# A change to a kernel

A Trainium2 kernel in raw Bass. Each change is traced through the code before it is run; then its result is given, and at the end why.

## The inputs

From the reference program:

~~~python
kernel_name = 'mk_gnn_preln_d2_gnn_r8_7c23f2'
~~~

The reference program's inputs, by name, type and shape:

~~~text
x: float32 [1250, 512]
src: int32 [20000]
dst: int32 [20000]
edge_attr_64: float32 [20000, 64]
L0_gnn_eps: float32 []
L0_gnn_W1: float32 [512, 1024]
L0_gnn_b1: float32 [1024]
L0_gnn_g1: float32 [1024]
L0_gnn_be1: float32 [1024]
L0_gnn_W2: float32 [1024, 512]
L0_gnn_b2: float32 [512]
L0_gnn_g2: float32 [512]
L0_gnn_be2: float32 [512]
L1_gnn_W1: float32 [1088, 512]
L1_gnn_b1: float32 [512]
L1_gnn_W2: float32 [512, 512]
L1_gnn_b2: float32 [512]
L1_gnn_W3: float32 [1024, 512]
L1_gnn_b3: float32 [512]
L1_gnn_W4: float32 [512, 512]
L1_gnn_b4: float32 [512]
L1_gnn_gamma: float32 [512]
L1_gnn_beta: float32 [512]
~~~

## The kernel

This version passes the check below. Parts that the changes do not touch are left out, as marked.

~~~python
from contextlib import ExitStack
import concourse.bass as bass
from concourse import mybir
ALU = mybir.AluOpType
ACT = mybir.ActivationFunctionType
F32 = mybir.dt.float32
F32R = mybir.dt.float32r
F16 = mybir.dt.float16
I16 = mybir.dt.int16
I32 = mybir.dt.int32
AX = mybir.AxisListType
P = 128
NODES, DIM, HID0, EDGE_DIM = 1250, 512, 1024, 64
EDGES = 20000
NT = -(-NODES // P)
NP = NT * P
# ... lines 17 to 20 left out
TILES = -(-EDGES // (GROUP * RING * P)) * GROUP * RING
GROUPS = TILES // GROUP
PAIRS = TILES // 2
# ... lines 24 to 38 left out
SLOT = 3
ASLOT = 3
# ... lines 41 to 54 left out
IDLE_SUMS, IDLE_AG = (2, 9, 0), 8
PW = 2 * P
EDGE_PAIRS = -(-EDGES // PW)
LAST = (EDGE_PAIRS - 1) // 2
EDGE_TILES = -(-EDGES // P)
# ... lines 60 to 66 stand in the diff
assert NODES <= NW <= NP
LN_EPS = BN_EPS = 1e-5
Z_MAX = 20.0
SQ_SCALE = 2.0 ** 33
SQ_BACK = 2.0 ** -66
# ... lines 72 to 80 left out
def gnn_kernel(nc, x, src_cols, dst_cols, dst_rows, edge_attr_t, eps, cols, rows, w01, w02,
               w1, w2, w3, w4, out):
    ctx = ExitStack()
    with ctx:
        place = [nc.sbuf_base + (-nc.sbuf_base) % 64]
        def sb(name, shape, dt=F32, at=None):
            size = 2 if dt in (F16, I16) else 4
            for n in shape[1:]:
                size *= n
            if at is None:
                at = place[0]
                place[0] += size + (-size) % 32
            return nc.alloc_sbuf_tensor_at(name, shape, dt, offset=at), at + size + (-size) % 32
        X, _ = sb("x_nodes", [P, NT, DIM])
        h_at = place[0]
        H, agg_at = sb("h_nodes", [P, NT, DIM])
        AGG, _ = sb("agg_nodes", [P, NT, DIM])
        t1_at = place[0]
        T1, _ = sb("act_t", [P, KD, NP])
        h1t_at = place[0]
        H1T, _ = sb("hidden_t", [P, KH, NP])
        wa_at = place[0]
# ... lines 103 to 106 left out
        W2_HI, _ = sb("w2_hi", [P, KD, DIM], F32R)
        W2_LO, _ = sb("w2_lo", [P, KD, DIM], F32R)
        WE_HI, _ = sb("we_hi", [P, DIM], F32R)
        WE_LO, w2_end = sb("we_lo", [P, DIM], F32R)
        b2_at = place[0]
        B2_R, _ = sb("b2_parts", [P, DIM], F32R)
        ONES_R, _ = sb("ones", [P, P], F32R)
        rows_at = place[0]
        ROWS, _ = sb("rows", [P, 5, DIM])
        IDENT, _ = sb("ident", [P, P])
        SRC, _ = sb("src", [P, TILES], I32)
        DST, _ = sb("dst", [P, TILES], I32)
        REL_G, _ = sb("dst_in_group", [P, TILES])
        FROM_LOW, _ = sb("from_low", [P, GROUPS])
        BELOW_LOW, _ = sb("below_low", [P, GROUPS])
        RANGE, _ = sb("tile_range", [1, R_WORDS * GROUPS], I32)
        MIN_ROW, _ = sb("lowest_row", [1, HALVES * GROUPS], I32)
        ANY, _ = sb("any_more", [1, 2 * HALVES + 1], I32)
        ONEHOT, _ = sb("onehot", [P, 2, 2, P], F32R)
        XHOT_R, _ = sb("onehot_extra_r", [P, 2, P], F32R)
        COLS, _ = sb("cols", [P, NCOLS])
        STATS, _ = sb("stats", [P, NT, 12])
        BSTATS, _ = sb("bn_stats", [P, KH, 6 * BLOCKS])
        MV, _ = sb("bn_mean_var", [P, KH, 2])
        LN_MV, _ = sb("ln_mean_var", [P, NT, 2])
        NBIAS, _ = sb("ln_bias", [P, NT])
        RSTD, _ = sb("rstd", [P, NT])
        TMP, _ = sb("tmp", [P, 5, NT])
        SCALE, _ = sb("bn_scale", [P, KH])
        SHIFT, _ = sb("bn_shift", [P, KH])
        EPS1, _ = sb("eps1", [P, 1])
        CONST, _ = sb("consts", [P, 2])
        PLACE, _ = sb("partition", [P, 1])
        iota_at = place[0]
        IOTA, _ = sb("iota", [P, NP])
# ... lines 142 to 149 stand in the diff
        DST_G, at = sb("dst_groups", [GROUPS, GROUP * P], I32, at=t1_at)
        RNG_G, at = sb("range_groups", [GROUPS, R_WORDS], I32, at=at)
        LOW2, at = sb("lowest_of_half", [GROUPS, HALVES], at=at)
        SPREAD, at = sb("lowest_on_diagonal", [GROUPS, GROUPS, HALVES], at=at)
        HIGH2, at = sb("highest_of_half", [GROUPS, HALVES], at=at)
        SPAN, at = sb("span", [GROUPS, HALVES], at=at)
        PASSED, at = sb("stretches_passed", [GROUPS, HALVES, MORE_MAX], at=at)
        NEG_DW, at = sb("minus_stretches", [P, MORE_MAX + 1], at=at)
# ... lines 158 to 162 left out
        NEG_TILE, at = sb("minus_tiles", [GROUPS, NT - 1], at=at)
        TILES_BELOW, at = sb("tiles_below", [GROUPS, 2, NT - 1], at=at)
        LOWS, at = sb("lowest_of_all", [GROUPS, HALVES * GROUPS], at=at)
        NEAR, at = sb("lowest_near", [GROUPS, 2, HALVES, HALVES * GROUPS], at=at)
        REACHED, at = sb("reached_by", [GROUPS, HALVES], at=at)
        RANGES_I, at = sb("ranges_int", [P, GROUPS, R_WORDS], I32, at=at)
        RANGES, at = sb("ranges", [P, GROUPS, R_WORDS], at=at)
        WINDOW, at = sb("in_window", [P, GROUPS], at=at)
        DSTF, at = sb("dst_f", [P, TILES], at=at)
        NEXT_G, at = sb("in_next_g", [P, TILES], at=at)
        SRC_I, at = sb("src_parts_int", [P, 2, TILES], I32, at=at)
        SRC_F, at = sb("src_parts", [P, 2, TILES], at=at)
        KEY, at = sb("key", [P, TILES], at=at)
        NEG_KEY, at = sb("minus_key", [P, TILES], at=at)
        NEG_LO, at = sb("minus_src_low", [P, TILES], at=at)
        WIDE_KEY, at = sb("wide_key", [P, TILES], at=at)
        REL_MIN, at = sb("dst_from_lowest", [P, TILES], at=at)
        assert at <= h1t_at
        LO_F, HI_F = SRC_F[:, 0, :], SRC_F[:, 1, :]
        COUNTS, at = sb("edge_counts", [P, NT, AW], I16, at=h1t_at)
        A_LO, at = sb("diagonal_lo", [P, ASLOT, P], F32R, at=at)
        LEFT_MAX, at = sb("left_max", [P, NT], at=at)
        FLAG, at = sb("row_has_left", [P, NT], F32R, at=at)
        AHEAD, at = sb("rows_ahead", [P, NT], F32R, at=at)
        SPARE_ROW, at = sb("spare_row", [P, NT], at=at)
        BELOW, at = sb("below", [P, P], F32R, at=at)
        assert at <= h1t_at + 4 * KH * NP
        KHOT, at = sb("key_onehot", [P, SLOT, MADE, KEYS], F16, at=wa_at)
        SHOT, at = sb("src_onehot", [P, SLOT, MADE, P], F16, at=at)
        ABS_D, at = sb("distances", [P, 2, KEYS + P], F16, at=at)
        HOTS_A, at = sb("both_onehots", [P, SLOT, KEYS + P], F16, at=at)
        XKHOT, at = sb("key_onehot_extra", [P, 2, KEYS], F16, at=at)
        XSHOT, at = sb("src_onehot_extra", [P, 2, P], F16, at=at)
        IOTA_H, at = sb("iota_half", [P, KEYS], F16, at=at)
        IOTA_K, at = sb("iota_wide_key", [P, NT, DW], at=at)
        assert at <= w2_end
        LEFT_I, _ = sb("digits_left_int", [P, NT, NP], I16, at=wa_at)
        LEFT, at = sb("digits_left", [P, NT, NP], F16, at=wa_at)
        SPARE_HOT, at = sb("spare_onehot", [P, NT, P], F32R, at=at)
        SPARE_HOT_H, at = sb("spare_onehot_half", [P, NT, P], F16, at=at)
        assert at <= w2_end
        A_HI, at = sb("counts_hi", [P, ASLOT, NP], F32R, at=wb_at)
        DIAG, at = sb("counts_diagonal", [P, 2, P], at=at)
        assert at <= w2_at
        H0_HI, _ = sb("h0_hi", [P, NT, DIM], F32R, at=agg_at)
        H0_LO, _ = sb("h0_lo", [P, NT, DIM], F32R, at=h_at)
        W2_RAW, WE_RAW = AGG[:, 0:KD, :], AGG[:, KD, :]
        W01_LO, _ = sb("w01_lo", [P, KD, HID0], F32R, at=wa_at)
        W01_HI, at = sb("w01_hi", [P, KD, HID0], F32R, at=w2_at)
        assert at <= w2_end
        W02_LO, _ = sb("w02_lo", [P, KH, DIM], F32R, at=wb_at)
        W02_HI, at = sb("w02_hi", [P, KH, DIM], F32R, at=agg_at)
        assert at <= t1_at
        Z0_HI, _ = sb("z0_t_hi", [P, KD, NP], F32R, at=t1_at)
# ... lines 217 to 220 left out
        H1_LO, _ = sb("hidden_lo", [P, KH, NP], F32R, at=h1t_at)
# ... lines 222 to 226 left out
        HT_HI, _ = sb("h_t_hi", [P, KD, NP], F32R, at=t1_at)
        HT_LO, _ = sb("h_t_lo", [P, KD, NP], F32R, at=h1t_at + 4 * KD * NP)
        W1_LO, _ = sb("w1_lo", [P, 2 * KD, DIM], F32R, at=wa_at)
        W1_HI, _ = sb("w1_hi", [P, 2 * KD, DIM], F32R, at=wb_at)
        PST, _ = sb("p_stage", [P, NT, DIM], at=h1t_at)
        EA, at = sb("mish1_work", [P, KD, PW], at=t1_at)
        EB, at = sb("mish2_work", [P, 2, DIM], at=at)
        HF, at = sb("h_full", [P, KD, PW], at=at)
        MSG, at = sb("message", [P, 2, DIM], at=at)
        MSG_HI, at = sb("message_hi", [P, 2, DIM], F32R, at=at)
        assert at <= h1t_at
        GP, at = sb("gather_pq", [P, 2 * SLOTS, DIM], at=h1t_at)
        AT_R, at = sb("edge_attr_parts", [P, SLOTS, PW], F32R, at=at)
        assert at <= h1t_at + 4 * KD * NP
        H_HI, at = sb("h_hi", [P, 2, KD, PW], F32R, at=h1t_at + 4 * KD * NP)
        H_LO, at = sb("h_lo", [P, 2, KD, PW], F32R, at=at)
        MSG_LO, at = sb("message_lo", [P, 2, DIM], F32R, at=at)
        assert at <= h1t_at + 4 * KH * NP
        EARLY_A, at = sb("mish1_work_early", [P, KD, PW], at=agg_at)
        EARLY_F, at = sb("h_full_early", [P, KD, PW], at=at)
        EARLY_HI, at = sb("h_hi_early", [P, KD, PW], F32R, at=at)
        EARLY_LO, at = sb("h_lo_early", [P, KD, PW], F32R, at=at)
# ... lines 249 to 259 left out
        AG_HI, _ = sb("agg_t_hi", [P, KD, NP], F32R, at=h1t_at + 4 * KD * NP)
        AG_LO, at = sb("agg_t_lo", [P, KD, NP], F32R, at=w2_at)
# ... lines 262 to 276 left out
        def u_part(b, o, n=1):
            first = KD * b + o
            return (UP_0, UP_1, UP_2)[first // 6][:, first % 6:first % 6 + n, :]
        BANKS = ctx.enter_context(nc.psum_tensor("banks", [P, 8, 512], F32))
        Z1, SEG, Z2 = BANKS[:, 0:2, :], BANKS[:, 2:4, :], BANKS[:, 4:8, :]
        TR = BANKS[:, 0:4, :]
        Z1v = Z1[:, :, :].rearrange("p b (c e) -> p (b c) e", c=2)
        FINAL_SEG = BANKS[:, 0, :]
        FINAL_WORK, FINAL_MSG = EA[:, 0:2, :], HF[:, 0:2, :]
# ... lines 286 to 292 stand in the diff
        idx_in, small_in, w01_in, w02_in = (sem(n) for n in ("idx_in", "small_in", "w01_in", "w02_in"))
        x_in = [sem(f"x_in{g}") for g in range(LG)]
        split_in, w1_in, w3a_in, w3_in, w4_in = (sem(n) for n in ("split_in", "w1_in", "w3a_in", "w3_in", "w4_in"))
        w3a_hi, w3a_lo, up_moved, rows_used = (sem(n) for n in ("w3a_hi_made", "w3a_lo_made", "up_moved", "rows_used"))
        low_spread, low_sent, any_made, counts_zero = (sem(n) for n in
            ("low_spread", "low_sent", "any_made", "counts_zero"))
        range_out, range_in, ranges_in, range_ready, extremes_made, table_made, table_summed = (sem(n) for n in
            ("range_out", "range_in", "ranges_in", "range_ready", "extremes_made", "table_made", "table_summed"))
        pool_const, dve_const, dve_chain = (sem(n) for n in ("pool_const", "dve_const", "dve_chain"))
        var_ready, std_ready, h_ready = (sem(n) for n in ("var_ready", "std_ready", "h_ready"))
        src_ready, key_ready, src_hot, key_hot, hot_act, distance_made = (sem(n) for n in
            ("src_ready", "key_ready", "src_hot", "key_hot", "hot_act", "distance_made"))
        counted, counts_added, x_added, h0_hi, h0_lo = (sem(n) for n in
            ("counted", "counts_added", "x_added", "h0_hi", "h0_lo"))
        diag_made, a_raw, a_hi, a_lo, z0_part, spare_flags, spare_hot, spare_sent, dve_spare = (sem(n) for n in
            ("diagonal_made", "a_raw_hi_made", "a_hi_made", "a_lo_made", "z0_part", "spare_flags", "spare_hot", "spare_sent", "dve_spare"))
        norm_done, scale_ready, drow_in, r2_moved, rows_in = (sem(n) for n in
            ("norm_done", "scale_ready", "drow_in", "r2_moved", "rows_in"))
        gat1 = [sem(f"gathered1_{j}") for j in range(SLOTS)]
        hot_ready, seg_done, agg_done = sem("hot_ready"), sem("seg_done"), sem("agg_done")
        last_hots = sem("last_hots")
        xhot_ready, xseg_done, xagg_done = sem("xhot_ready"), sem("xseg_done"), sem("xagg_done")
        tr_done = sem("tr_done")
        w3_hi, w3_lo, ag_hi, ag_lo = (sem(n) for n in
            ("w3_hi_made", "w3_lo_made", "ag_hi_made", "ag_lo_made"))
        mm_done, mm_moved = sem("mm_done"), sem("mm_moved")
        bn_ready, bn_applied = sem("bn_ready"), sem("bn_applied")
        w01_hi, w01_lo, w02_hi, w02_lo, w1_hi, w1_lo = (sem(n) for n in
            ("w01_hi_made", "w01_lo_made", "w02_hi_made", "w02_lo_made", "w1_hi_made", "w1_lo_made"))
# ... lines 322 to 329 stand in the diff
            ("z1_done", "a_exp", "a_sq", "a_ln", "a_r", "h_hi", "h_lo"))
        h_full = [sem(f"h_full_{h}") for h in range(2)]
        z2_done, b2_in, b2_first, b2_second = (sem(n) for n in ("z2_done", "b2_row_in", "b2_in_first_tile", "b2_in_second_tile"))
        b_exp, b_sq, b_ln, b_r, msg_full, msg_hi, msg_lo = (sem(n) for n in
            ("b_exp", "b_sq", "b_ln", "b_r", "msg_full", "msg_hi", "msg_lo"))
        u_bias, u_exp, u_cut, u_sq, u_ln, u_r, u_ready = (sem(n) for n in
            ("u_bias", "u_exp", "u_cut", "u_sq", "u_ln", "u_r", "u_ready"))
        w4_hi, w4_lo, u_hi, u_lo = (sem(n) for n in ("w4_hi_made", "w4_lo_made", "u_hi_made", "u_lo_made"))
        y_done, y_moved, gamma_done, log_var, rstd_ready = (sem(n) for n in
            ("y_done", "y_moved", "gamma_done", "log_var", "rstd_ready"))
        y_mean, y_shift, y_gamma = (sem(n) for n in ("y_mean_negated", "y_shift_made", "y_times_gamma"))
        out_ready, out_last, out_stored = (sem(n) for n in ("out_ready", "out_last", "out_stored"))
        block = ctx.enter_context(nc.Block())
        def range_words(row, word, n):
            return RANGE[0:1, bass.ds(R_WORDS * row + word, n)]
        def live(s):
            return not isinstance(s, int) or 0 <= s < EDGE_PAIRS
        def tiles(s):
            return min(2, EDGE_TILES - 2 * s) if isinstance(s, int) else 2
# ... lines 349 to 352 left out
        def after(s, first):
            return not isinstance(s, int) or s >= first
# ... lines 355 to 382 left out
        def _(sp):
# ... lines 384 to 387 left out
                sp.dma_start(X[:, a:b, :], x[a * P:b * P, :].rearrange("(t p) d -> p t d", p=P)).then_inc(x_in[g], 16)
            sp.dma_start(COLS[:, :], cols).then_inc(small_in, 16)
            sp.dma_start(EPS1[:, :], eps.partition_broadcast(P)).then_inc(small_in, 16)
            sp.wait_ge(range_ready, 1)
            sp.dma_start(r_tab[:, :], RNG_G[:, :]).then_inc(range_out, 16)
# ... lines 393 to 426 stand in the diff
            for half in range(2):
                sp.dma_start(WE_RAW[EDGE_DIM * half:EDGE_DIM * (half + 1), :], w1[2 * DIM:, :]).then_inc(split_in, 16)
            for nt in range(NT):
                sp.wait_ge(mm_moved, FREE + MM_PQ + nt + 1)
# ... lines 431 to 440 stand in the diff
                sp.wait_ge(q_moved, nt + 1)
                sp.dma_start(q_tab[nt * P:(nt + 1) * P, :], AGG[:, nt, :]).then_inc(q_stored, 16)
            def further_attributes(s, j):
                sp.wait_ge(z1_done, s - SLOTS + 1)
                attributes(s, j)
            sp.wait_ge(mm_done, MM_U)
            with sp.Fori(1, 1 + KD) as i:
                for j in range(SLOTS):
                    further_attributes(SLOTS * i + j, j)
                sp.dma_start(WB[:, bass.ds(i - 1, 1), :].rearrange("p o n -> p (o n)"),
                             w3[bass.ds(DIM + (i - 1) * P, P), :]).then_inc(w3_in, 16)
            with sp.Fori(1 + KD, EDGE_PAIRS // SLOTS) as i:
                for j in range(SLOTS):
                    further_attributes(SLOTS * i + j, j)
            for s in range(EDGE_PAIRS // SLOTS * SLOTS, EDGE_PAIRS):
                further_attributes(s, s % SLOTS)
# ... lines 457 to 467 left out
        def _(pool):
# ... lines 469 to 492 left out
            def table(ins):
                steps[0] += 1
                ins.then_inc(table_made, 1)
            def lowest_and_highest():
                pool.wait_ge(extremes_made, 2)
                table(nc.gpsimd.tensor_copy(RNG_G[:, R_MIN:R_MIN + HALVES], LOW2[:, :]))
                table(nc.gpsimd.tensor_scalar(ENDS[:, 0:1], LOW2[:, 0:1], LOW2[:, 1:2], None, ALU.min))
                table(nc.gpsimd.tensor_scalar(ENDS[:, 1:2], HIGH2[:, 0:1], HIGH2[:, 1:2], None, ALU.max))
                table(nc.gpsimd.tensor_tensor(SPAN[:, :], HIGH2[:, :], LOW2[:, :], ALU.subtract))
                pairs = [GROUPS, HALVES, HALVES * GROUPS]
                table(nc.gpsimd.tensor_tensor(NEAR[:, 0, :, :], LOWS[:, :].rearrange("g (o k) -> g o k", o=1).broadcast_to(pairs),
                                              LOW2[:, :].rearrange("g (h o) -> g h o", o=1).broadcast_to(pairs), ALU.subtract))
            def stretches():
                pool.wait_ge(table_made, steps[0])
                table(nc.gpsimd.tensor_tensor(WIDTH[:, :], ENDS[:, 1:2], ENDS[:, 0:1], ALU.subtract))
                for h in range(HALVES):
                    table(nc.gpsimd.tensor_scalar(PASSED[:, h, :], NEG_DW[0:GROUPS, 1:MORE_MAX + 1], SPAN[:, h:h + 1], 0.0, ALU.add, ALU.is_ge))
                for k in range(2):
                    table(nc.gpsimd.tensor_scalar(TILES_BELOW[:, k, :], NEG_TILE[:, :], ENDS[:, k:k + 1], 0.0, ALU.add, ALU.is_ge))
                table(nc.gpsimd.tensor_scalar(NEAR[:, 1, :, :], NEAR[:, 0, :, :], 0.0, None, ALU.is_le))
            def first_tiles():
                pool.wait_ge(table_made, steps[0])
                table(nc.gpsimd.tensor_scalar(MULTI[:, :], WIDTH[:, :], float(P), None, ALU.is_ge))
                table(nc.gpsimd.tensor_scalar(ONE_TILE[:, :], WIDTH[:, :], float(P), None, ALU.is_lt))
                table(nc.gpsimd.tensor_scalar(NEXT[:, :], ENDS[:, 0:1], float((NT - 1) * P), None, ALU.is_lt))
                table(nc.gpsimd.tensor_scalar(NEAR[:, 0, :, :], NEAR[:, 0, :, :], -float(DW), None, ALU.is_gt))
            def further_tiles():
                pool.wait_ge(table_made, steps[0])
                table(nc.gpsimd.tensor_scalar(NEXT[:, :], NEXT[:, :], 2.0, -1.0, ALU.mult, ALU.add))
                table(nc.gpsimd.tensor_tensor(NEAR[:, 0, :, :], NEAR[:, 0, :, :], NEAR[:, 1, :, :], ALU.mult))
                assert steps[0] == TABLES_SUMMED, steps
            def ranges_of_groups():
                pool.wait_ge(table_summed, 3)
                table(nc.gpsimd.tensor_copy(RNG_G[:, R_LOW:R_LOW + 1], TILE_OF[:, 0:1]))
                table(nc.gpsimd.tensor_tensor(EXTRA[:, :], TILE_OF[:, 1:2], TILE_OF[:, 0:1], ALU.subtract))
                table(nc.gpsimd.tensor_scalar(WRAP[:, :], TILE_OF[:, 0:1], -float(P), ENDS[:, 0:1], ALU.mult, ALU.add))
                table(nc.gpsimd.tensor_scalar(RNG_G[:, R_NEXT:R_NEXT + 1], NEXT[:, :], TILE_OF[:, 0:1], None, ALU.add))
                table(nc.gpsimd.tensor_copy(RNG_G[:, R_MORE:R_MORE + HALVES], SPAN[:, :]))
                table(nc.gpsimd.tensor_scalar(RNG_G[:, R_MANY:R_MANY + HALVES], REACHED[:, :], float(MANY), None, ALU.is_gt))
            def tables_ready():
                pool.wait_ge(table_made, steps[0])
                table(nc.gpsimd.tensor_scalar(RNG_G[:, R_EXTRA:R_EXTRA + 1], EXTRA[:, :], MULTI[:, :], None, ALU.mult))
                table(nc.gpsimd.tensor_scalar(RNG_G[:, R_WRAP:R_WRAP + 1], WRAP[:, :], ONE_TILE[:, :], None, ALU.mult))
# ... lines 536 to 542 left out
            for n in range(GROUPS):
# ... lines 544 to 550 left out
                if n == TABLES_AT + 2 * TABLES_STEP:
                    first_tiles()
                if n == TABLES_AT + 3 * TABLES_STEP:
                    further_tiles()
                if n == SUMS_AT + SLOT + 1:
# ... lines 556 to 561 stand in the diff
                for nt in range(NT):
                    if done:
# ... lines 564 to 569 stand in the diff
                nc.gpsimd.tensor_copy(W02_HI[:, k, :], WB[:, k, :]).then_inc(w02_hi, 1)
            for k in range(KH):
# ... lines 572 to 587 stand in the diff
                nc.gpsimd.tensor_tensor(W1_LO[:, k, :], WA[:, k, :], W1_HI[:, k, :].bitcast(F32), ALU.subtract).then_inc(w1_lo, 1)
            pool.wait_ge(idx_in, 32)
            def gather_p(s):
                j = s % SLOTS
                if s >= SLOTS:
                    pool.wait_ge(z1_done, s - SLOTS + 1)
                for k in range(tiles(s)):
                    nc.gpsimd.indirect_dma_start(
                        GP[:, 2 * j + k, :], None, p_tab[:, :],
                        bass.IndirectOffsetOnAxis(ap=SRC[:, 2 * s + k:2 * s + k + 1], axis=0)).then_inc(gat1[j], 16)
            def gather_q(s):
                j = s % SLOTS
                pool.wait_ge(gat1[j], 64 * (s // SLOTS) + 16 * tiles(s))
                for k in range(tiles(s)):
                    nc.gpsimd.indirect_dma_start(
                        GP[:, 2 * j + k, :], None, q_tab[:, :],
                        bass.IndirectOffsetOnAxis(ap=DST[:, 2 * s + k:2 * s + k + 1], axis=0),
                        compute_op=ALU.add).then_inc(gat1[j], 16)
            pool.wait_ge(p_stored, TABLE_STORED)
            for s in range(SLOTS):
# ... lines 608 to 611 left out
            for k in range(KD):
                pool.wait_ge(w3a_hi, k + 1)
                nc.gpsimd.tensor_tensor(W3A_LO[:, k, :], WA[:, k, :], W3A_HI[:, k, :].bitcast(F32), ALU.subtract).then_inc(w3a_lo, 1)
            pool.wait_ge(q_stored, TABLE_STORED)
            for s in range(SLOTS - 1):
                gather_q(s)
            def w3_piece(n):
                return slice(None), n * W3_PIECE // DIM, slice(n * W3_PIECE % DIM, n * W3_PIECE % DIM + W3_PIECE)
# ... lines 620 to 623 left out
            def w3_low(n):
                at = w3_piece(n)
                pool.wait_ge(w3_hi, n + 1)
                nc.gpsimd.tensor_tensor(W3B_LO[at[0], at[1], at[2]], WB[at[0], at[1], at[2]],
                                        W3B_HI[at[0], at[1], at[2]].bitcast(F32), ALU.subtract).then_inc(w3_lo, 1)
            for s in range(SLOTS, EDGE_PAIRS):
                gather_p(s)
                gather_q(s - 1)
                if s == SLOTS + 1:
# ... lines 633 to 650 left out
            for k in range(KD):
                nc.gpsimd.tensor_tensor(W4_LO[:, k, :], W4[:, k, :], W4_HI[:, k, :].bitcast(F32), ALU.subtract).then_inc(w4_lo, 1)
            def u_high(n):
                b, q = n // UPAIRS, n % UPAIRS
                at = (slice(2 * q, 2 * q + 2), slice(b * BW, (b + 1) * BW))
# ... lines 656 to 668 left out
        def _(pe):
            extras = pe.alloc_register("pe_extras")
            pe.reg_mov(extras, 1)
            more = pe.alloc_register("pe_more")
# ... lines 673 to 682 left out
            def extra_tiles(more_tiles, bank, hots, rows):
                with pe.If(more_tiles > 0):
                    with pe.Fori(0, more_tiles) as _:
# ... lines 686 to 688 left out
                        segment_sum(bank, hots, rows).then_inc(xseg_done, 1)
# ... lines 690 to 697 left out
            def count_group(n, g):
# ... lines 699 to 710 left out
                count_edges(2 * g if joined else 2 * g + 1, (SHOT[:, g, 2, :], HOTS_A[:, g, KEYS:]),
                            (KHOT[:, g, 2, :], HOTS_A[:, g, 0:KEYS]), first=not joined).then_inc(counted, 1)
# ... lines 713 to 728 left out
            with pe.If(any_more > 0):
# ... lines 730 to 736 left out
                for c in range(NT):
                    first, last = c == 0, c == NT - 1
# ... lines 739 to 759 left out
            for w, parts in enumerate(Z0_PARTS):
                for c in range(NT):
# ... lines 762 to 764 left out
                    high, low = A_HI[:, m % ASLOT, :], A_LO[:, m % ASLOT, :]
# ... lines 766 to 776 left out
                    for part in order:
                        if w == 1 and c == 0 and part[1] in (3, 4):
                            pe.wait_ge(z0_lo, part[1] - 2)
# ... lines 780 to 810 left out
            def product_t(base, weights, acts, kn, on, ready, count, between=None):
# ... lines 812 to 818 left out
                for k in range(kn):
                    pe.wait_ge(ready, count(k))
# ... lines 821 to 874 left out
            def z1(s, slot, gathered, loaded):
                pe.wait_ge(gat1[slot], gathered)
                for b in range(2):
                    if after(s, 1):
                        pe.wait_ge(h_full[b], s)
                    for c in (2 * b, 2 * b + 1):
                        for k in range(tiles(s)):
                            pe.matmul(Z1v[:, c, k * P:(k + 1) * P], GP[:, 2 * slot + k, c * P:(c + 1) * P],
                                      IDENT[:, :], is_transpose=True, skip_group_check=True,
                                      start=(c == 2 * b and k == 0), stop=False)
                    if b == 0:
                        pe.wait_ge(attr_in[slot], loaded)
                    for c in (2 * b, 2 * b + 1):
                        for w in (WE_HI, WE_LO):
                            mm = pe.matmul(Z1v[:, c, 0:P * tiles(s)], w[:, c * P:(c + 1) * P], AT_R[:, slot, 0:P * tiles(s)],
                                           skip_group_check=True, start=False, stop=(w is WE_LO and c == 2 * b + 1))
                mm.then_inc(z1_done, 1)
            def z2(s, j, k):
                at, e = Z2[:, 2 * j + k, :], slice(k * P, (k + 1) * P)
# ... lines 894 to 908 left out
                if k == tiles(s) - 1:
                    mm.then_inc(z2_done, 1)
            MSG_ROWS = [m[:, k, :] for k in range(2) for m in (MSG_HI, MSG_LO)]
            FINAL_ROWS = [m.rearrange("p c e -> p (c e)") for m in (FINAL_HI, FINAL_LO)]
            def segment1(s, j, last):
# ... lines 914 to 920 left out
                bank, rows = (FINAL_SEG, FINAL_ROWS) if final else (SEG[:, 0, :], MSG_ROWS)
                for n, row in enumerate(rows):
                    hot = FINAL_HOT if final else ONEHOT[:, j, n // 2, :]
                    mm = pe.matmul(bank, hot, row, start=(j == 0 and n == 0), stop=(last and n == len(rows) - 1))
                mm.then_inc(seg_done, 1)
            def extras1(more_tiles, s):
                final = isinstance(s, int) and s == FINAL
                extra_tiles(more_tiles, SEG[:, 1, :], [XHOT_R[:, k, :] for k in range(tiles(s)) for _ in range(2)],
                            FINAL_ROWS if final else MSG_ROWS)
            def edge_step(s, slot, gathered, loaded, group):
                j = slot % 2
                if live(s - 4):
                    more_tiles = load_extra(group)
                if live(s):
                    z1(s, slot, gathered, loaded)
                if live(s - 2) and tiles(s - 2) == 2:
                    z2(s - 2, j, 1)
                if live(s - 4):
                    segment1(s - 4, j, j == 1 or isinstance(s, int) and s - 4 == EDGE_PAIRS - 1)
                if live(s - 1):
                    z2(s - 1, 1 - j, 0)
                if live(s - 4):
                    extras1(more_tiles, s - 4)
            pe.wait_ge(w3a_lo, KD)
            pe.wait_ge(mm_moved, FREE + MM_PQ + NT)
            for b in range(BLOCKS):
                for o in range(KD):
                    n = KD * b + o
                    if n == 2:
                        pe.wait_ge(q_moved, NT)
                    if n >= 4:
                        pe.wait_ge(up_moved, n - 3)
# ... lines 953 to 967 stand in the diff
            pe.wait_ge(agg_done, SUMS1 + EDGE_GROUPS)
            def y_product(nt):
                if nt >= 4:
                    pe.wait_ge(y_moved, nt - 3)
                nodes = slice(nt * P, min((nt + 1) * P, NW))
# ... lines 973 to 1004 left out
        def _(act):
            def move_hi_node(target, nt, base, done, scale=1.0):
                act.wait_ge(tr_done, base + nt + 1)
                nc.scalar.mul(target[:, :, nt * P:(nt + 1) * P],
                              TR[:, (base + nt) % 4, :].rearrange("p (c e) -> p c e", c=KD), scale).then_inc(done, 1)
# ... lines 1010 to 1066 left out
            def counts_high(m):
# ... lines 1068 to 1070 left out
                for first, end in ((512, NP), (0, 512)) if m == 0 else ((0, NP),):
                    nc.scalar.copy(A_HI[:, m % ASLOT, first:end], COUNTS[:, c, first:end]).then_inc(a_raw, 1)
# ... lines 1073 to 1149 left out
            def exp1(s):
# ... lines 1151 to 1153 left out
                nc.scalar.activation(z1_work(s)[:, :, 0:P * tiles(s)], Z1v[:, :, 0:P * tiles(s)], ACT.Exp).then_inc(a_exp, 1)
            def sq1(s):
                act.wait_ge(a_exp, s + 1)
                nc.scalar.activation(z1_work(s)[:, :, 0:P * tiles(s)], z1_work(s)[:, :, 0:P * tiles(s)], ACT.Square, bias=SQ_SCALE, scale=SQ_SCALE).then_inc(a_sq, 1)
            def log1(s):
                act.wait_ge(a_sq, s + 1)
                nc.scalar.activation(z1_work(s)[:, :, 0:P * tiles(s)], z1_work(s)[:, :, 0:P * tiles(s)], ACT.Ln, bias=1.0, scale=SQ_BACK).then_inc(a_ln, 1)
            def inv1(s):
                act.wait_ge(a_ln, s + 1)
                nc.scalar.activation(z1_work(s)[:, :, 0:P * tiles(s)], z1_work(s)[:, :, 0:P * tiles(s)], ACT.Exp, scale=-1.0).then_inc(a_r, 1)
# ... lines 1164 to 1182 left out
            def b2_second_tile(s, j):
                nc.scalar.copy(Z2[:, 2 * j + 1, :], B2_ROW[:, 0, :]).then_inc(b2_second, 1)
            def edge_step(s, j):
                if live(s):
                    exp1(s)
                    sq1(s)
                    log1(s)
                if live(s - 2):
                    exp2(s - 2, j)
                if live(s):
                    inv1(s)
                if live(s - 2):
                    sq2(s - 2)
                if after(s, 3) and live(s - 1) and tiles(s - 1) == 2:
                    b2_second_tile(s - 1, 1 - j)
                if live(s - 2):
                    log2(s - 2)
                if live(s - 2):
                    inv2(s - 2)
# ... lines 1202 to 1275 left out
        def _(dve):
# ... lines 1277 to 1293 left out
            def ln_scale(g, count, groups=LN_GROUPS):
                a, b = groups[g]
                dve.wait_ge(std_ready, count + g + 1)
# ... lines 1297 to 1299 left out
            def batch_norm(source, on, gamma, beta, base, var, between=None, behind_last=None):
                for o in range(on):
                    c = slice(o, o + 1)
                    for b, (first, end) in enumerate(BN_PIECES):
                        dve.wait_ge(mm_moved, FREE + base + BLOCKS * o + b + 1)
                        nc.vector.bn_stats(BSTATS[:, o, 6 * b:6 * b + 6], source[:, o, first:end]).then_inc(dve_chain, 1)
# ... lines 1306 to 1317 left out
                    nc.vector.tensor_tensor(SHIFT[:, c], COLS[:, beta + o:beta + o + 1], TMP[:, 1, c], ALU.subtract).then_inc(bn_ready, 1)
            def move_lo_node(target, high, nt, base, high_made, done, scale=1.0):
                dve.wait_ge(high_made, nt + 1)
                at = slice(nt * P, (nt + 1) * P)
                nc.vector.scalar_tensor_tensor(target[:, :, at], TR[:, (base + nt) % 4, :].rearrange("p (c e) -> p c e", c=KD),
                                               scale, high[:, :, at].bitcast(F32), ALU.mult, ALU.subtract).then_inc(done, 1)
# ... lines 1324 to 1336 left out
            def add_sums(n, row, bank):
                next_tile = dve.snap(range_regs[n][R_NEXT], min_val=0, max_val=NT - 1)
                for nt, where in ((low_tile(n), FROM_LOW), (next_tile, BELOW_LOW)):
                    at = node_tile(nt)
                    ins = nc.vector.scalar_tensor_tensor(at, bank, where[:, bass.ds(row, 1)], at, ALU.mult, ALU.add)
                return ins
            def sums_extra(n, rel, tile, hots, bank, added):
                past = dve.snap(range_regs[n][R_EXTRA], min_val=0, max_val=NT - 1)
                with dve.If(past > 0):
                    low = low_tile(n)
# ... lines 1347 to 1364 left out
            for n, (start, count) in enumerate(((mm_moved, FREE),
                                                (xhot_ready, 1), (xseg_done, 1), (xagg_done, 1))):
                nc.vector.memset(TMP[:, 0, n:n + 1], 0.0).then_inc(start, count)
# ... lines 1368 to 1422 left out
            def counts_more(n, half):
                past = dve.snap(range_regs[0][HALVES + half], min_val=0, max_val=MORE_MAX)
                with dve.If(past > 0):
                    low = dve.snap(range_regs[0][half], min_val=0, max_val=NP - 1)
                    with dve.Fori(0, past) as k:
                        dve.reg_mov(past_low, low + DW * k + DW)
                        first = dve.snap(past_low, min_val=0, max_val=NP - 1)
# ... lines 1430 to 1440 left out
                        nc.vector.tensor_tensor(counts_at(first), counts_at(first), counted_in(XBANK), ALU.add).then_inc(xagg_done, 1)
# ... lines 1442 to 1444 left out
            def add_half(n, half):
# ... lines 1446 to 1448 left out
                first = dve.snap(range_regs[g][half], min_val=0, max_val=NP - 1)
                nc.vector.tensor_tensor(counts_at(first), counts_at(first), counted_in(2 * g + half), ALU.add).then_inc(counts_added, HALVES // parts_of(n))
# ... lines 1451 to 1454 left out
            def add_between_hots(n):
                dve.wait_ge(counted, n + 1)
                add_half(n, 0)
                first = key_one(n + 2, 0)
                if parts_of(n) > 1:
                    add_half(n, 1)
                if n + 2 == GROUPS - 1:
                    first.then_inc(key_hot, 1)
# ... lines 1463 to 1466 left out
            def spare_rows():
                made = [0]
                def spare_link(ins):
                    made[0] += 1
                    ins.then_inc(dve_spare, 1)
                    dve.wait_ge(dve_spare, made[0])
                wait_extras()
                spare_link(nc.vector.memset(AHEAD[:, :].bitcast(F32), 0.0))
                for n in range(MORE_AT, GROUPS):
                    load_stretch(n % SLOT, n)
                    dve.wait_ge(counted, n + 1)
                    for half in range(parts_of(n)):
                        first = dve.snap(range_regs[n % SLOT][half], min_val=0, max_val=NP - 1)
# ... lines 1480 to 1504 left out
            def split_h0(nt):
                dve.wait_ge(h_ready, nt + 1)
                dve.wait_ge(h0_hi, nt + 1)
                nc.vector.tensor_tensor(H0_LO[:, nt, :], H[:, nt, :], H0_HI[:, nt, :].bitcast(F32), ALU.subtract).then_inc(h0_lo, 1)
# ... lines 1509 to 1573 left out
            def diagonal_low(m):
# ... lines 1575 to 1579 left out
                nc.vector.tensor_tensor(A_LO[:, m % ASLOT, :], DIAG[:, m % 2, :], A_HI[:, m % ASLOT, at].bitcast(F32), ALU.subtract).then_inc(a_lo, 1)
# ... lines 1581 to 1584 left out
            def move_z0(w, n, done):
                f, bank, col, node, size = Z0_PARTS[w][n]
                dve.wait_ge(z0_hi, done + (n == 2))
                nc.vector.tensor_tensor(z0_low(f)[:, node:node + size], BANKS[:, bank, col:col + size],
                                        Z0_HI[:, f, node:node + size].bitcast(F32), ALU.subtract).then_inc(z0_lo, 1)
# ... lines 1590 to 1609 left out
            for m in range(len(SPLIT_STEPS), NT + 2):
                counts_step(m)
                if W01_AT <= m < W01_AT + KD:
                    c = m - W01_AT
                    dve.wait_ge(w01_hi, c + 1)
                    nc.vector.tensor_tensor(W01_LO[:, c, :], WA0[:, c, :], W01_HI[:, c, :].bitcast(F32), ALU.subtract).then_inc(w01_lo, 1)
# ... lines 1616 to 1622 left out
            def hidden_low(k):
                dve.wait_ge(h1_hi, k + 1)
                nc.vector.tensor_tensor(H1_LO[:, k, 0:NW], H1T[:, k, 0:NW], hidden_hi(k)[:, 0:NW].bitcast(F32), ALU.subtract).then_inc(h1_lo, 1)
# ... lines 1626 to 1683 left out
            nc.vector.tensor_tensor(W2_LO[:, 0:2, :], W2_RAW[:, 0:2, :], W2_HI[:, 0:2, :].bitcast(F32), ALU.subtract).then_inc(dve_chain, 1)
            low_ht(6, 7)
            nc.vector.tensor_tensor(W2_LO[:, 2:4, :], W2_RAW[:, 2:4, :], W2_HI[:, 2:4, :].bitcast(F32), ALU.subtract).then_inc(dve_chain, 1)
            low_ht(7, 8)
            nc.vector.tensor_tensor(WE_LO[:, :], WE_RAW, WE_HI[:, :].bitcast(F32), ALU.subtract).then_inc(dve_chain, 1)
            low_ht(8, 9)
            nc.vector.tensor_tensor(B2_R[32:33, :], ROWS[32:33, ROW_B2, :], B2_R[32:33, :].bitcast(F32), ALU.subtract).then_inc(dve_chain, 1)
# ... lines 1691 to 1708 left out
            def hi1(s, j):
# ... lines 1710 to 1715 left out
                nc.vector.tensor_copy(h_high(s, j)[:, :, 0:P * tiles(s)], h_full_of(s)[:, :, 0:P * tiles(s)]).then_inc(h_hi, 1)
            def lo1(s, j):
                dve.wait_ge(h_hi, s + 1)
                nc.vector.tensor_tensor(h_low(s, j)[:, :, 0:P * tiles(s)], h_full_of(s)[:, :, 0:P * tiles(s)],
                                        h_high(s, j)[:, :, 0:P * tiles(s)].bitcast(F32), ALU.subtract).then_inc(h_lo, 1)
# ... lines 1721 to 1727 left out
            def b2_first_tile(s, j):
                dve.wait_ge(msg_full, s - 1)
                nc.vector.tensor_copy(Z2[:, 2 * j, :], B2_ROW[:, 0, :]).then_inc(b2_first, 1)
# ... lines 1731 to 1735 left out
            def lo2(s):
                dve.wait_ge(msg_hi, s + 1)
                nc.vector.tensor_tensor(MSG_LO[:, :, :], MSG[:, :, :], MSG_HI[:, :, :].bitcast(F32), ALU.subtract).then_inc(msg_lo, 1)
# ... lines 1739 to 1751 left out
            def edge_step(s, j, i):
                if live(s):
                    for h in range(2):
                        full1(s, h)
                if live(s - 3):
                    hi2(s - 3)
                if live(s):
                    hi1(s, j)
                if live(s - 3):
                    lo2(s - 3)
                if live(s - 2):
                    message(s - 2, j)
                if live(s - 2):
                    hots1(s - 2, j)
                    if live(s):
                        b2_first_tile(s, j)
                if live(s):
                    lo1(s, j)
                if live(s - 3):
                    sums1(s - 3, i - 2 + j, j == 0)
                if live(s - 2) and j == 0:
                    load_range(0, i - 1)
# ... lines 1774 to 1795 left out
            nc.vector.tensor_tensor(FINAL_LO, FINAL_MSG, FINAL_HI.bitcast(F32), ALU.subtract).then_inc(msg_lo, 1)
# ... lines 1797 to 1821 left out
            def u_low(n):
                o, nodes = u_at(n)
                dve.wait_ge(u_hi, n + 1)
                nc.vector.tensor_tensor(U_LO[:, o, nodes], UT[:, o, nodes], U_HI[:, o, nodes].bitcast(F32), ALU.subtract).then_inc(u_lo, 1)
# ... lines 1826 to 1836 left out
            def y_gamma_last(nt):
                dve.wait_ge(var_ready, VAR_LN3 + nt + 1)
                nc.vector.scalar_tensor_tensor(H[:, nt, :], H[:, nt, :], LN_MV[:, nt, 0:1], ROWS[:, ROW_GAMMA, :],
                                               ALU.subtract, ALU.mult).then_inc(gamma_done, 1)
# ... lines 1841 to 1871 left out
def kernel(**inputs):
# ... lines 1873 to 1886 left out
    rows = ["L1_gnn_b1", "L1_gnn_b2", "L1_gnn_beta", "L1_gnn_b4", "L1_gnn_gamma"]
# ... lines 1888 to 1909 left out
~~~

## The check

Each version is built for the chip and then run in the instruction-level simulator with its race detector on. The run must end, and the outputs must be finite and agree with the reference within bounds. A version can fail by a data race, a semaphore race, a deadlock, NaN or inf, wrong values, a read of memory that it has not written, or a refusal by the build. The simulator fills memory that was never written with NaN and refuses most reads of bytes that still belong to an earlier tile.

## Change 1, to the kernel above

~~~diff
--- before.py
+++ after.py
@@ -60,7 +60,7 @@
 FINAL = EDGE_PAIRS - 1
 assert EDGE_TILES == 2 * FINAL + 1 and FINAL % 2 == 0
 SLOTS = 4
-ATTR_BREAK = 20
+ATTR_STEPS, ATTR_FIRST, ATTR_SECOND = PAIRS // 4, 6, 14
 BLOCKS = 4
 BW = -(-NODES // (2 * BLOCKS)) * 2
 NW = BLOCKS * BW
@@ -142,8 +142,8 @@
         XWORK_0, _ = sb("mish3_work_0", [P, 2, BW], at=iota_at)
         XWORK_1, _ = sb("mish3_work_1", [P, 2, BW], at=b2_at)
         XWORK = (XWORK_0[:, :, :], XWORK_1[:, :, :])
-        AT_RAW, _ = sb("edge_attr", [P, 2, PW])
-        B2_ROW, _ = sb("b2_row", [P, 1, DIM], at=place[0] - 4 * 2 * PW)
+        AT_RAW, _ = sb("edge_attr", [P, 2, 2, PW])
+        B2_ROW, _ = sb("b2_row", [P, 1, DIM], at=place[0] - 4 * 4 * PW)
         AT_HI, _ = sb("edge_attr_hi", [P, 2, PW], F32R)
         AT_LO, _ = sb("edge_attr_lo", [P, 2, PW], F32R)
         assert place[0] <= nc.sbuf_usable_end
@@ -286,7 +286,7 @@
         FINAL_HI, FINAL_LO, FINAL_HOT = H_HI[:, 1, 0:2, :], H_LO[:, 1, 0:2, :], H_LO[:, 1, 2, 0:P]
         p_tab = nc.dram_tensor("p_table", [NP, DIM], F32)
         q_tab = nc.dram_tensor("q_table", [NP, DIM], F32)
-        at_tab = nc.dram_tensor("attr_parts", [PAIRS, P, PW], F32)
+        at_tabs = [nc.dram_tensor(f"attr_{n}", [PAIRS, EDGE_DIM, PW], F32) for n in ("high", "low")]
         r_tab = nc.dram_tensor("range_table", [GROUPS, R_WORDS], I32)
         def sem(name):
             return ctx.enter_context(nc.semaphore(name))
@@ -322,8 +322,8 @@
         z0_hi, z0_lo, h1_hi, h1_lo, ht_hi, ht_lo = (sem(n) for n in
             ("z0_hi_made", "z0_lo_made", "h1_hi_made", "h1_lo_made", "ht_hi_made", "ht_lo_made"))
         q_moved, p_stored, q_stored = sem("q_moved"), sem("p_stored"), sem("q_stored")
-        attr_raw = [sem(f"attr_raw{j}") for j in range(2)]
-        attr_stored = [sem(f"attr_stored{j}") for j in range(2)]
+        attr_raw = [sem(f"attr_raw_in{j}") for j in range(2)]
+        attr_stored = [[sem(f"attr_{n}_stored{j}") for j in range(2)] for n in ("high", "low")]
         attr_in = [sem(f"attr_in{j}") for j in range(SLOTS)]
         attr_hi, attr_lo = sem("attr_hi"), sem("attr_lo")
         z1_done, a_exp, a_sq, a_ln, a_r, h_hi, h_lo = (sem(n) for n in
@@ -393,34 +393,39 @@
             sp.wait_ge(range_out, 16)
             sp.dma_start(RANGES_I[:, :, :], r_tab[:, :].partition_broadcast(P)).then_inc(ranges_in, 16)
             sp.dma_start(RANGE[0:1, :], r_tab.rearrange("(o s) j -> o (s j)", o=1)).then_inc(range_in, 16)
+            def two_pairs(table, n, count):
+                return table[bass.ds(2 * n, 2 * count), :, :].rearrange("(q o) p e -> (o p) q e", o=2)
+            def load_raw(m, j):
+                sp.dma_start(AT_RAW[:, j, :, :], two_pairs(edge_attr_t, 2 * m, 2)).then_inc(attr_raw[j], 16)
+            def store_parts(n, j):
+                for made, part, table, stored in ((attr_hi, AT_HI, at_tabs[0], attr_stored[0]), (attr_lo, AT_LO, at_tabs[1], attr_stored[1])):
+                    sp.wait_ge(made, n + 1)
+                    sp.dma_start(two_pairs(table, n, 1), part[:, j:j + 1, :].bitcast(F32)).then_inc(stored[j], 16)
+            def split_step(m, j, more=True):
+                for k in range(2):
+                    store_parts(2 * m + k, k)
+                if more:
+                    load_raw(m + 2, j)
+            def split_steps(first, end):
+                with sp.Fori(first // 2, end // 2) as i:
+                    for j in range(2):
+                        split_step(2 * i + j, j)
             sp.wait_ge(counts_added, HALVES * GROUPS)
             for c in range(KD):
                 sp.dma_start(WA0[:, c, :], w01[c * P:(c + 1) * P, :]).then_inc(w01_in, 16)
+            for j in range(2):
+                load_raw(j, j)
+            split_steps(0, ATTR_FIRST)
             sp.wait_ge(z0_part, 2 * NT)
             for c in range(KD):
                 sp.dma_start(WB[:, 2 * c:2 * c + 2, :], w02[2 * c * P:2 * (c + 1) * P, :].rearrange("(k p) n -> p k n", p=P)).then_inc(w02_in, 16)
-            def load_raw(n, j):
-                sp.dma_start(AT_RAW[:, j, :], edge_attr_t[bass.ds(2 * n, 2), :, :].rearrange("o p e -> (o p) e")).then_inc(attr_raw[j], 16)
-            def store_parts(n, j):
-                for done, part, rows in ((attr_hi, AT_HI, slice(0, EDGE_DIM)), (attr_lo, AT_LO, slice(EDGE_DIM, P))):
-                    sp.wait_ge(done, n + 1)
-                    for k in range(2):
-                        sp.dma_start(at_tab[bass.ds(2 * n + k, 1), rows, :].rearrange("o p e -> (o p) e"),
-                                     part[EDGE_DIM * k:EDGE_DIM * (k + 1), j, :].bitcast(F32)).then_inc(attr_stored[j], 16)
-            def split_pairs(first, end):
-                with sp.Fori(first // 2, end // 2) as i:
-                    for j in range(2):
-                        store_parts(2 * i + j, j)
-                        load_raw(2 * i + 2 + j, j)
-            for j in range(2):
-                load_raw(j, j)
-            split_pairs(0, ATTR_BREAK)
+            split_steps(ATTR_FIRST, ATTR_SECOND)
             sp.wait_ge(mm_done, MM_2)
             sp.dma_start(ROWS[:, :, :], rows.partition_broadcast(P)).then_inc(rows_in, 16)
             sp.dma_start(WA[:, :, :], w1[0:2 * DIM, :].rearrange("(k p) n -> p k n", p=P)).then_inc(w1_in, 16)
-            split_pairs(ATTR_BREAK, PAIRS // 2 - 2)
+            split_steps(ATTR_SECOND, ATTR_STEPS - 2)
             for j in range(2):
-                store_parts(PAIRS // 2 - 2 + j, j)
+                split_step(ATTR_STEPS - 2 + j, j, more=False)
             sp.dma_start(B2_ROW[:, :, :], rows[ROW_B2:ROW_B2 + 1, :].partition_broadcast(P)).then_inc(b2_in, 16)
             sp.wait_ge(mm_done, MM_PQ)
             sp.dma_start(W2_RAW, w2.rearrange("(k p) n -> p k n", p=P)).then_inc(split_in, 16)
@@ -431,10 +436,13 @@
                 sp.dma_start(p_tab[nt * P:(nt + 1) * P, :], PST[:, nt, :]).then_inc(p_stored, 16)
             sp.dma_start(WA[:, 0:KD, :], w3[0:DIM, :].rearrange("(k p) n -> p k n", p=P)).then_inc(w3a_in, 16)
             sp.wait_ge(p_stored, TABLE_STORED)
-            for j in range(2):
-                sp.wait_ge(attr_stored[j], 16 * PAIRS)
+            for stored in attr_stored:
+                for j in range(2):
+                    sp.wait_ge(stored[j], 16 * ATTR_STEPS)
             def attributes(s, j):
-                sp.dma_start(AT_R[:, j, :].bitcast(F32), at_tab[bass.ds(s, 1), :, :].rearrange("o p e -> (o p) e")).then_inc(attr_in[j], 16)
+                for rows, table in ((slice(0, EDGE_DIM), at_tabs[0]), (slice(EDGE_DIM, P), at_tabs[1])):
+                    sp.dma_start(AT_R[rows, j, :].bitcast(F32),
+                                 table[bass.ds(s, 1), :, :].rearrange("o p e -> (o p) e")).then_inc(attr_in[j], 16)
             for s in range(SLOTS):
                 attributes(s, s)
             for nt in range(NT):
@@ -556,6 +564,19 @@
                     ranges_of_groups()
                 if n == SUMS_AT + SLOT + 1 + TABLES_STEP:
                     tables_ready()
+            def attr_parts(first, end):
+                for m in range(first, end):
+                    pool.wait_ge(attr_raw[m % 2], 16 * (m // 2 + 1))
+                    for k in range(2):
+                        if m > 0:
+                            pool.wait_ge(attr_stored[0][k], 16 * m)
+                        nc.gpsimd.tensor_copy(AT_HI[:, k, :], AT_RAW[:, m % 2, k, :]).then_inc(attr_hi, 1)
+                    for k in range(2):
+                        pool.wait_ge(attr_hi, 2 * m + k + 1)
+                        if m > 0:
+                            pool.wait_ge(attr_stored[1][k], 16 * m)
+                        nc.gpsimd.tensor_tensor(AT_LO[:, k, :], AT_RAW[:, m % 2, k, :], AT_HI[:, k, :].bitcast(F32),
+                                                ALU.subtract).then_inc(attr_lo, 1)
             pool.wait_ge(counts_added, HALVES * GROUPS)
             pool.wait_ge(h0_hi, NT)
             for done, part in enumerate((H0_HI, H0_LO)):
@@ -564,6 +585,7 @@
                         pool.wait_ge(x_added, 16 * NT)
                         pool.wait_ge(h0_lo, NT)
                     nc.gpsimd.dma_start(X[:, nt, :], part[:, nt, :].bitcast(F32), accum_op=ALU.add).then_inc(x_added, 16)
+            attr_parts(0, ATTR_FIRST)
             pool.wait_ge(x_added, 32 * NT)
             pool.wait_ge(w02_in, 16 * KD)
             for k in range(KH):
@@ -572,16 +594,7 @@
                 pool.wait_ge(w02_hi, k + 1)
                 nc.gpsimd.tensor_tensor(W02_LO[:, k, :], WB[:, k, :], W02_HI[:, k, :].bitcast(F32), ALU.subtract).then_inc(w02_lo, 1)
             nc.gpsimd.memset(T1[:, :, NW:NP], 0.0).then_inc(pool_const, 1)
-            def attr_parts(n):
-                j = n % 2
-                pool.wait_ge(attr_raw[j], 16 * (n // 2 + 1))
-                if n >= 2:
-                    pool.wait_ge(attr_stored[j], 64 * (n // 2))
-                nc.gpsimd.tensor_copy(AT_HI[:, j, :], AT_RAW[:, j, :]).then_inc(attr_hi, 1)
-                pool.wait_ge(attr_hi, n + 1)
-                nc.gpsimd.tensor_tensor(AT_LO[:, j, :], AT_RAW[:, j, :], AT_HI[:, j, :].bitcast(F32), ALU.subtract).then_inc(attr_lo, 1)
-            for n in range(PAIRS // 2):
-                attr_parts(n)
+            attr_parts(ATTR_FIRST, ATTR_STEPS)
             pool.wait_ge(bn_ready, KH + KD)
             for k in range(2 * KD):
                 pool.wait_ge(w1_hi, k + 1)
@@ -953,15 +966,15 @@
                     u_terms(Z2[:, n % 4, 0:BW], W3A_HI, W3A_LO, HT_HI, HT_LO, o, b)
                     if n in Z1_BEHIND:
                         s = Z1_BEHIND.index(n)
-                        z1(s, s, 64, 16)
+                        z1(s, s, 64, 32)
             z2(0, 0, 0)
             for s in range(2, SLOTS):
-                edge_step(s, s, 64, 16, None)
+                edge_step(s, s, 64, 32, None)
             with pe.Fori(1, EDGE_PAIRS // SLOTS) as i:
                 for j in range(SLOTS):
-                    edge_step(SLOTS * i + j, j, 64 * (i + 1), 16 * (i + 1), 2 * i + (j - 4) // 2)
+                    edge_step(SLOTS * i + j, j, 64 * (i + 1), 32 * (i + 1), 2 * i + (j - 4) // 2)
             for s in range(EDGE_PAIRS - EDGE_PAIRS % SLOTS, EDGE_PAIRS + 4):
-                edge_step(s, s % SLOTS, 64 * (s // SLOTS) + 32 * tiles(s), 16 * (s // SLOTS + 1), (s - 4) // 2)
+                edge_step(s, s % SLOTS, 64 * (s // SLOTS) + 32 * tiles(s), 32 * (s // SLOTS + 1), (s - 4) // 2)
             idle_products(1, IDLE_AG)
             extra_sums = pe.snap(extras)
             pe.wait_ge(xagg_done, extra_sums)
~~~

### Trace

1. The diff, hunk by hunk.
 - Constants: `ATTR_BREAK` goes; `ATTR_STEPS = PAIRS // 4`, `ATTR_FIRST` 6 and `ATTR_SECOND` 14 arrive.
 - SBUF: `AT_RAW` doubles to `[P, 2, 2, PW]`; `B2_ROW` is placed 4*4*PW back.
 - DRAM: `at_tab` becomes `at_tabs`, a high and a low table.
 - Semaphores: `attr_stored` becomes [high/low][k].
 - SP: loads of four pairs, one DMA per part, six steps ahead of the `z0_part` wait.
 - SP: final waits of 16*ATTR_STEPS; `attributes` uses two DMAs.
 - Pool: `attr_parts(first, end)` runs in two pieces, the first before the `x_added` wait.
 - PE: the `loaded` counts go from 16 to 32.

2. Trip counts. 20000 edges give EDGE_TILES 157 and EDGE_PAIRS 79. GROUP and RING are left out; any GROUP*RING dividing 160 gives TILES 160, PAIRS 80 and ATTR_STEPS 20, which fits the old even split at 20. SP runs m = 0..5, 6..13, 14..17, then 18 and 19 without a load. Loads are 0, 1 and m+2 for m = 0..17, so 0..19, each once. Another TILES, such as 168, would give 21 and skip a step; no printed line shows that.

3. Shapes. `two_pairs(edge_attr_t, 2 * m, 2)` takes `ds(4m, 4)`, rearranged to 128 rows, q = 2 and 256 columns. The (o p) pair merges because o steps 64*256 and p steps 256. `AT_RAW[:, j, :, :]` is [128, 2, 256]. At m = 19 it reads pairs 76..79, in bounds. A store takes `ds(2n, 2)` with q = 1 against `part[:, j:j+1, :]`, both [128, 1, 256]. At n = 39 it writes pairs 78 and 79.

4. Is the data layout kept? Pair 2n+o lands in rows o*64+p of the raw tile and in table entry 2n+o. `attributes` puts high in rows 0:64 and low in 64:128 of `AT_R`, which is where the removed `at_tab` rows stood. The values reaching `z1` are the same.

5. Space. With NT 10, NP 1280, KD 4 and KH 8: X, H and AGG 61440; T1 20480; H1T 40960; WA and WB 32768 (their lines are left out, but W1_LO and W1_HI need 16384 each); W2 and WE 20480. That is 176128. B2_R, ONES, ROWS and IDENT add 13312, for 189440. SRC, DST and REL_G 1920, FROM_LOW and BELOW_LOW 320, RANGE about 1600, MIN_ROW 320, ANY 32, the one-hots 3072 give 196704. The small columns from STATS to PLACE add 1920, IOTA 5120, and AT_RAW with AT_HI and AT_LO 8192, for 211936 plus COLS.
 The Trainium skill's SBUF page puts about 208 KiB, 212992, as usable after the descriptor scratch. Roughly 1 KiB is left for COLS and the base. COLS of some tens of columns takes about 160 bytes. It fits narrowly; the base is not printed.

6. `B2_ROW`. AT_RAW is 2*2*256*4 = 4096 bytes, a multiple of 32, and 4*4*256 = 4096, so B2_ROW starts at AT_RAW and takes 2048 of it. Could its load overwrite raw data still being read? SP has passed `attr_hi` 40 and `attr_lo` 40 in the last `store_parts`, so every Pool read is finished.

7. Raw slots. Load m+2 into slot j follows `store_parts(2m+1, 1)`, which waits `attr_hi` ≥ 2m+2 and `attr_lo` ≥ 2m+2. Both Pool reads of that slot are done. Pool waits 16*(m//2+1): m=0 needs 16, m=2 needs 32, m=19 needs 160. One load per semaphore is in flight, so another DMA's partial increments cannot meet the wait.

8. Parts. At step m the copy into `AT_HI[:, k]` waits `attr_stored[0][k]` ≥ 16*m: m stores, the last being n = 2(m-1)+k. The store of step m is issued only after that copy. The `AT_LO` wait on `attr_stored[1][k]` has the same count. At m = 19 it is 304; SP's last wait is 320. The subtract waits `attr_hi` ≥ 2m+k+1, so its read after the copy is ordered.

9. The removed wait of 64*(n//2) covered low stores too, and so the previous subtract. Can the new copy into `AT_HI[:, k]` overtake the subtract of step m-1 that reads it? Only the high store is waited for now. Both run on Pool over the same partitions. The Trainium skill's GPSIMD page says that a core starts instruction N+1 when it has finished its share of N, and that the hazard is between different cores' partitions. Each core reads and later writes its own 16 partitions here, so this write after a read keeps its order. It is a write after a read, not a read of unfinished data; it remains the thinnest spot, since no semaphore spells it out to the race detector.

10. A cycle between SP and Pool? Pool's `attr_parts(0, 6)` needs raw loads 0..5; SP issues them after `counts_added` and needs only `attr_hi` and `attr_lo` up to 12, which those six steps give. Pool's order high 0, high 1, low 0, low 1 waits only on stores of the previous step, while SP's order high, low, high, low waits on made parts. No circle forms. Ahead of it, Pool's accumulates wait for `h0_hi`, `h0_lo` and `x_added`, none printed as depending on SP's later lines.

11. Next, SP waits `z0_part` and loads w02; Pool is at `w02_in`, splits W02, sets T1's tail, then runs steps 6..19. SP stops after step 13 for MM_2, with raw 14 and 15 loaded. Pool needs raw 16 only after 15, and by then the W02 parts and the memset that layer 2 needs are made. SP resumes at 14 after MM_2. `bn_ready` is waited for only after `attr_parts`, as in the old order. No deadlock.

12. Earlier use of memory. AT_RAW, AT_HI and AT_LO have their own addresses; printed aliases do not touch them except B2_ROW. WB is still loaded after `z0_part`, so A_HI is not overwritten. Buffers in the left-out declarations cannot be judged.

13. `attr_in`. Two DMAs of 16 give 32 per use. The next load into a slot waits `z1_done` ≥ s-3, after PE passed the full 32*(s//4); PE's wait for use s is 32*(s//4+1). At i=1, 64; at s=78, 32*20 = 640. Rows 0:64 and 64:128 are disjoint, and both are read only after the full count. The table reads follow all four `attr_stored` waits.

14. Legality. Pool copies and subtracts touch SBUF only; the DMAs do not cast, because F32R is bitcast to F32 on both stores and loads. Register offsets in `ds` and waits stood in the old code's form too, on SP.

15. Weighing. No wait is short by a count and no cycle is seen. The riskiest new access is the `AT_HI` copy over the previous subtract's read, closed by per-core order on Pool; after it come the narrow SBUF margin and the hidden TILES. A pass is the forecast.

Verdict before the run: it passes the check (chance of passing: 82 in 100).

### Result

The version failed with a data race.

~~~text
RaceCondition: Single-core race (core 0)
WRITE(edge_attr_hi_92) without proper synchronization with prior op READ(edge_attr_hi_92) which is Pool instruction #151, but this WRITE is only synchronized with Pool instructions through #150.
Prior Instruction I-933 :  PL TensorTensor wait:S[attr_hi]>=1 out=[dt.float32r@edge_attr_lo_93_set:[[512, 128], [1, 256]]] in=[dt.float32@edge_attr_90_set:[[1024, 128], [1, 256]], dt.float32@edge_attr_hi_92_set:[[512, 128], [1, 256]]] op=AluOpType.subtract  update:S[attr_lo]++1
Current Instruction I-938 :  PL TensorCopy wait:S[attr_high_stored0]>=16 out=[dt.float32r@edge_attr_hi_92_set:[[512, 128], [1, 256]]] in=[dt.float32@edge_attr_90_set+512:[[1024, 128], [1, 256]]]  update:S[attr_hi]++1
~~~

## Trying a fix

Step 9 of the trace met this pair and took Pool order to close it; the check does not. I-933, Pool #151, is the `AT_LO` subtract of m=0, k=0, which reads `AT_HI[:, 0, :]`. I-938 is the copy of m=1, k=0 into the same bytes. Its wait, `attr_high_stored0` >= 16, proves only the high store, which needed `attr_hi` >= 1; the second subtract's wait for `attr_hi` >= 2 gives the order through #150. The removed wait of 64 * (n // 2) also counted low stores, hence the subtract; the new `attr_stored[0][k]` wait lost that. A repair must order every copy after the previous step's subtract of the same half. Waiting on `attr_lo` >= 2 * m covers both k and keeps the high and low stores separate.

~~~diff
--- before.py
+++ after.py
@@ -568,4 +568,6 @@
                 for m in range(first, end):
                     pool.wait_ge(attr_raw[m % 2], 16 * (m // 2 + 1))
+                    if m > 0:
+                        pool.wait_ge(attr_lo, 2 * m)
                     for k in range(2):
                         if m > 0:
~~~

Before step m exactly 2 * m subtracts have been issued, so the wait counts all of them and leaves no earlier increment uncounted. Those subtracts depend only on older copies and stores, so no cycle forms. `AT_LO` is still guarded by its store wait, and raw slots by SP's waits on both counts. No space changes. What remains is a later fault in left-out lines, such as the table layout or the two `attr_in` loads. Chance of passing: 88 in 100.

The patched version passed the check.

The run confirms that the missing Pool order was the fault; the patched version was not run on a chip. The patch cures it with more order than needed: at k = 0 `2 * m - 1` would do, so the copy also waits for the other half's subtract. The forecast puts "the table layout or the two `attr_in` loads" in "left-out lines"; both are printed in the diff.

## Why change 1 failed

The deciding rule comes from the message: Pool program order alone does not count as synchronization. Before the change, low stores in the shared count protected the copy. On a chip, the Trainium skill's GPSIMD page names the hazard as a different core's partitions; both operands span 128 partitions from partition 0, so each core overwrites only what it has read itself. By that page only the checker objects, and the added wait answers the check rather than a fault shown on a chip; neither version was run on one.

The trace in hindsight. Step 9 went wrong. It named the exact pair and noted that "no semaphore spells it out to the race detector", but closed it on "Each core reads and later writes its own 16 partitions here". It assumed that the checker grants Pool the per-core order that the page describes for the chip. Step 15 repeated that closing.

The printed code hinted otherwise, for a read after a write: Pool waits `attr_hi` between its own copy and subtract, and `w02_hi` likewise, although both run on one engine over the same partitions. Step 9 also saw that the removed wait had covered the previous subtract, but did not ask for a replacement.

The counts of steps 7, 8 and 13 recount correctly. Step 2 is too wide in saying that any GROUP*RING dividing 160 gives TILES 160: by the printed formula 1 and 2 give 157 and 158. This played no part in the failure. The narrow space margin of step 5 was no fault: the build got as far as the race check, and the patched version has the same allocation.

To carry over. When one semaphore counting several stores is split per part, check for each Pool overwrite that some wait still covers the last Pool read of that buffer. The race detector did not accept Pool program order here.
